# A change to a kernel

A Trainium2 kernel in raw Bass. Each change is traced through the code before it is run; then its result is given, and at the end why.

## The kernel

This version passes the check below. Parts that the changes do not touch are left out, as marked.

~~~python
from contextlib import ExitStack
import concourse.bass as bass
from concourse import mybir
F32 = mybir.dt.float32
F32R = mybir.dt.float32r
BF16 = mybir.dt.bfloat16
F16 = mybir.dt.float16
I32 = mybir.dt.int32
ALU = mybir.AluOpType
ACT = mybir.ActivationFunctionType
AX_X = mybir.AxisListType.X
ds = bass.ds
P = 128
B, T, C = 2, 2048, 256
TOK = B * T
E, TOPK = 8, 2
FF, SF = 256, 512
KC = C // P
KS = SF // P
TIMES = 256
STEP = B * TIMES
NSTEP = T // TIMES
# ... lines 23 to 25 left out
WALL = 2 * FF + C
TILES = TOK * TOPK // P + E - 1
# ... lines 28 to 30 left out
PIECE = 256
NPIECE = T // PIECE
# ... lines 33 to 48 left out
def at_least(eng, sem, value):
    if isinstance(value, int) and value <= 0:
        return
    eng.wait_ge(sem, value)
class Own:
    def __init__(self, eng, sem):
        self.eng, self.sem, self.n = eng, sem, 0
# ... lines 56 to 64 left out
    def __init__(self, eng, sem, at, per, done=0):
        self.eng, self.sem, self.base, self.per, self.n = eng, sem, at.i * per + done, per, 0
# ... lines 67 to 76 left out
def build(nc, x, decay, first, wvr, wo, gate_w, gate_b, w_all, w_first, b_all, ws13, bs1, bs3, ws2, out):
# ... lines 78 to 80 left out
    nw_d = nc.dram_tensor("first_rows", (2 * E, 2 * FF), F32, kind="Internal").ap()
    y_d = nc.dram_tensor("expert_rows", (TILES * P, C), F32, kind="Internal").ap()
    with ExitStack() as kept:
        def sb(name, shape, dt, stack=kept, side=None):
            return stack.enter_context(nc.sbuf_tensor(name, shape, dt, side=side))
        ident = sb("ident", [P, P], F32)
        slots = sb("slots", [P, TOPK, NT], I32)
        gates = sb("gates", [P, TOPK, NT], F32)
        tile_tok = sb("tile_tok", [P, TILES], I32)
        tile_exp = sb("tile_exp", [P, TILES], I32)
# ... lines 91 to 94 left out
        with ExitStack() as experts:
            y = [sb(f"y{b}", [P, 2, C], F32, experts, "right") for b in range(2)]
            firsts1 = sb("firsts1", [P, 2, KC, PIECE], F32, experts, "right")
            w_hi = sb("w_hi", [P, E, KC, WALL], F32R, experts, "right")
            w_lo = sb("w_lo", [P, E, KC, WALL], F32R, experts, "right")
# ... lines 100 to 108 stand in the diff
            vr_hi, vr_lo = (sb(f"vr_{s}", [P, KC, 2 * C], F32R) for s in ("hi", "lo"))
            col_hi0 = sb("col_hi0", [P, KC, STEP], F32R)
            col_lo0 = sb("col_lo0", [P, KC, STEP], F32R)
# ... lines 112 to 117 left out
            raw_vr = sb("raw_vr", [P, KC, 2 * C], F32, experts, "right")
            rows_hi = sb("rows_hi", [P, Q, C], F32R, experts, "right")
            experts_sync, experts_gpsimd, experts_tensor, experts_scalar, experts_vector, over = run_experts(
                nc, kept, placed, xn_d, y_d, y, y_stored, firsts1, coef_stored, tab_d, vec_tf, vec_td, ident, tile_tok, tile_exp, w_hi, w_lo,
                        terms, (rows, rows_hi, gT, rows_b), (raw_vr, vr_hi, vr_lo), (col0, col_hi0, col_lo0),
# ... lines 123 to 130 left out
        with nc.Block() as block:
# ... lines 132 to 151 left out
            @block.vector
            def _(dve):
                route_vector(dve)
# ... lines 155 to 161 stand in the diff
        def bank(name, shape):
            return ctx.enter_context(nc.psum_tensor(name, shape, F32))
# ... lines 164 to 170 stand in the diff
        SOON = 4
        w_parts = [w[:].rearrange("p e k n -> p (e k) n") for w in (w_hi, w_lo)]
        maps = [sb(f"map{n}", [P, NT * E], F32) for n in range(7)]
# ... lines 174 to 178 left out
        early = sb("early", [P, 1], F32)
        gw = sb("gw", [P, KC, E], F32)
        gb = sb("gb", [E, 1], F32)
        w_neg = sb("w_neg", [P // 2, 2 * FF], F32)
        first_r = sb("first_r", [P // 2, 2 * FF], F32R)
        pick_e = sb("pick_e", [P // 2, E], F32R)
        off127 = sb("off127", [P, 1], F32)
        ones_f = sb("ones_f", [P, P], F32)
        dense = sb("dense", [P, NT, E], F32)
        behind = sb("behind", [P, NT], F32)
        before_f = sb("before_f", [P, P], F32)
        ones = sb("ones", [P, P], BF16)
        before = sb("before", [P, P], BF16)
# ... lines 192 to 214 left out
        after = [t[:].rearrange("p q c -> p (q c)").bitcast(F16) for t in xin]
# ... lines 216 to 232 left out
        ps_w = [ps_G[0][:], ps_G[1][:]] + [ps_L[b][:].rearrange("p q n -> p (q n)") for b in range(2)]
        s_const = sem("s_const")
        s_pool = sem("s_pool")
        s_small = sem("s_small")
        s_xin = [sem(f"s_xin{b}") for b in range(NX)]
# ... lines 238 to 244 stand in the diff
        s_negl = sem("s_negl")
        s_neg = sem("s_neg")
        s_negd = sem("s_negd")
# ... lines 248 to 251 left out
        s_whi = sem("s_whi")
        s_wlo = sem("s_wlo")
# ... lines 254 to 264 left out
        s_xout = [sem(f"s_xout{b}") for b in range(NN)]
        s_Tout = sem("s_Tout")
        s_terms = sem("s_terms")
# ... lines 268 to 278 left out
        s_tok = sem("s_tok")
# ... lines 280 to 283 left out
        def store_columns(sp, i):
            sp.wait_ge(s_xT, i + 1)
            sp.dma_start(xT_d[:, i, :], xT[i][:].rearrange("p k n -> p (k n)")).then_inc(s_Tout, 16)
        def less_first(pool, i):
            e, k = divmod(i, KC)
            index = lane_i[:, e:e + 1] if k == 0 else row_of1[:, e:e + 1]
            pool.wait_ge(s_w[i], 16)
            pool.sem_inc(s_lgo, 1)
            pool.indirect_dma_start(
                out=w_parts[1][:, i, 0:2 * FF].bitcast(F32), out_offset=None, in_=nw_d,
                in_offset=bass.IndirectOffsetOnAxis(ap=index, axis=0), compute_op=ALU.add
            ).then_inc(s_less[i], 16)
        def made_hi(act, i):
            act.wait_ge(s_dif, i + 1)
            nc.scalar.activation(w_parts[1][:, i, 0:2 * FF].bitcast(F32), ps_w[i % 4], ACT.Copy).then_inc(s_low, 1)
# ... lines 299 to 316 stand in the diff
                for b in range(B):
                    sp.dma_start(xin[a.buf(NX)][:, b * HALF:(b + 1) * HALF, :],
                                 xv[ds(a.i, 1), :, b, :, :].rearrange("o p h c -> p (o h) c")
                                 ).then_inc(s_xin[a.buf(NX)], 16)
            def load_w(i):
                sp.dma_start(w_parts[1][:, i, :].bitcast(F32), wv[ds(i, 1)].rearrange("o p n -> p (o n)")
# ... lines 323 to 334 left out
            def step(a):
# ... lines 336 to 338 left out
                for b in range(B):
                    sp.dma_start(xnv[ds(a.i, 1), :, b, :, :].rearrange("o p h c -> p (o h) c"),
                                 xn[a.buf(NN)][:, b * HALF:(b + 1) * HALF, 1:C + 1]
                                 ).then_inc(s_xout[a.buf(NN)], 16)
# ... lines 343 to 348 left out
        def gpsimd(pool):
# ... lines 350 to 353 left out
            own.mark(nc.gpsimd.memset(ident[:], 0.0))
            own.wait()
            nc.gpsimd.affine_select(out=ident[:], in_=ident[:], compare_op=ALU.not_equal, fill=1.0,
# ... lines 357 to 359 left out
            nc.gpsimd.iota(lane_i[:], pattern=[[1, P]], base=0, channel_multiplier=0).then_inc(s_const, 1)
# ... lines 361 to 367 left out
            nc.gpsimd.memset(terms[:], 0.0).then_inc(s_terms, 1)
            pool.wait_ge(s_terms, 1)
            nc.gpsimd.memset(terms[:, :, 3 * E:3 * E + 2], 1.0).then_inc(s_terms, 1)
            pool.wait_ge(s_negl, 32)
            nc.gpsimd.tensor_scalar(w_neg[:], w_neg[:], -1.0, None, ALU.mult).then_inc(s_neg, 1)
# ... lines 373 to 377 left out
            for i in range(MADE, E * KC):
                less_first(pool, i)
        def scalar(act):
# ... lines 381 to 388 left out
            def step(a, more=True):
# ... lines 390 to 392 left out
                nc.scalar.activation(xT[a.i][:, 0, :], ps_T[a.buf(2)][0][:], ACT.Copy)
                nc.scalar.activation(xT[a.i][:, 1, :], ps_T[a.buf(2)][1][:], ACT.Copy).then_inc(s_xT, 1)
                if a.i > 0:
                    logit(a.plus(-1))
            def split(i):
                split_hi(act, i)
# ... lines 399 to 401 left out
            for i in range(NSTEP - 1):
                step(At(0, i, NSTEP))
                if i == 4:
                    act.wait_ge(s_neg, 1)
                    nc.scalar.activation(first_r[:], w_neg[:], ACT.Copy).then_inc(s_firsts, 1)
            def exps(n, first_step, last_step):
                t = slice(first_step * Q, last_step * Q)
                act.wait_ge(s_shift, n + 1)
                nc.scalar.activation(score[:, t], work[:, t], ACT.Exp).then_inc(s_exp, 1)
            nc.scalar.activation(early[0:E, :], gb[:], ACT.Exp)
            exps(0, 0, EARLY)
            step(At(0, NSTEP - 1, NSTEP), False)
            logit(At(0, NSTEP - 1, NSTEP))
            exps(1, EARLY, NSTEP)
            act.wait_ge(s_second, 2)
# ... lines 417 to 430 stand in the diff
                at_least(pe, s_xT, a.i - 1)
                for k in range(KC):
                    for q in range(Q):
                        mm = nc.tensor.transpose(ps_T[a.buf(2)][k][:, q * P:(q + 1) * P],
                                                 xn[a.buf(NN)][:, q, k * P:(k + 1) * P], ident[:])
# ... lines 436 to 443 left out
            def back(a):
# ... lines 445 to 447 left out
                for q in range(Q):
                    mm = nc.tensor.transpose(ps_logit[a.i][:, q, :], gated[a.buf(2)][:, q * P:(q + 1) * P],
                                             ident[:])
# ... lines 451 to 460 left out
            def less(i):
                e, k = divmod(i, KC)
                pe.wait_ge(s_w[i], 16)
                if i >= 4:
                    pe.wait_ge(s_low, i - 3)
                rows = P if k == 0 else P - 1
# ... lines 467 to 483 stand in the diff
                pe.wait_ge(s_hotd, n + 1)
                for g in range(BATCH):
                    mm = nc.tensor.matmul(ps_tok, hot_in[n % 2][:, :, g], hot_tok[n % 2][:, :, g],
# ... lines 487 to 492 stand in the diff
            nc.vector.tensor_copy(lane_b[:], lane_i[:, :, None].broadcast_to([P, P, BATCH]))
            nc.vector.tensor_copy(tok_b[:], tok_i[:])
# ... lines 495 to 497 left out
            nc.vector.tensor_scalar(off127[:], row[:], float(P - 1), float(E), ALU.is_ge, ALU.mult
                                    ).then_inc(s_off, 1)
# ... lines 500 to 505 stand in the diff
            nc.vector.memset(keep[:], 1.0)
            nc.vector.tensor_copy(before[:], before_f[:]).then_inc(s_mask, 1)
# ... lines 508 to 524 left out
            def norm(a):
# ... lines 526 to 530 left out
                at_least(dve, s_xout[a.buf(NN)], a.uses(NN) * 32)
                for q in range(Q):
                    ins = nc.vector.tensor_scalar(xn[a.buf(NN)][:, q, 0:C], xin[a.buf(NX)][:, q, :],
                                                  mv[a.buf(2)][:, q, 0:1], rstd[a.buf(2)][:, q:q + 1],
                                                  ALU.subtract, ALU.mult)
# ... lines 536 to 548 left out
            def choose(n, first_step, last_step):
# ... lines 550 to 555 left out
                ins = nc.vector.tensor_tensor(work[:, t], logits[:, t], wide(red[:, t]), ALU.subtract)
                ins.then_inc(s_shift, 1)
                dve.wait_ge(s_shift, n + 1)
                own.link(nc.vector.scalar_tensor_tensor(
                    out=work2[:, t], in0=work[:, t], scalar=0.0,
                    in1=desc[:, None, :].broadcast_to([P, count, E]), op0=ALU.is_equal, op1=ALU.mult))
                own.link(nc.vector.tensor_reduce(red[:, t], work2[:, t], AX_X, ALU.max))
                own.link(nc.vector.tensor_tensor(hot[0][:, t], work2[:, t], wide(red[:, t]), ALU.is_equal))
                own.link(nc.vector.scalar_tensor_tensor(out=left[:, t], in0=hot[0][:, t], scalar=-3e38,
                                                        in1=work[:, t], op0=ALU.mult, op1=ALU.add))
# ... lines 566 to 568 left out
                own.link(nc.vector.tensor_tensor(work2[:, t], work2[:, t],
                                                 desc[:, None, :].broadcast_to([P, count, E]), ALU.mult))
# ... lines 571 to 574 left out
            def share(n, first_step, last_step):
# ... lines 576 to 580 left out
                own.mark(nc.vector.tensor_tensor(score[:, t], score[:, t],
                                                 gates[:, 0, t][:, :, None].broadcast_to([P, count, E]), ALU.mult))
# ... lines 583 to 585 left out
            nc.vector.tensor_tensor(first_r[32:P // 2, :], w_neg[32:P // 2, :], first_r[32:P // 2, :].bitcast(F32),
                                    ALU.subtract).then_inc(s_firsts, 1)
# ... lines 588 to 596 left out
            own.link(nc.vector.tensor_tensor_scan(out=filled[:].rearrange("p e j -> p (e j)"),
                                                  data0=keep[:].rearrange("p e j -> p (e j)"),
                                                  data1=ps_cnt[:, 1, :], initial=0.0,
                                                  op0=ALU.mult, op1=ALU.add))
            own.link(nc.vector.tensor_tensor(place[:], filled[:], total, ALU.subtract))
# ... lines 602 to 606 left out
            own.link(nc.vector.tensor_tensor_scan(out=last[:], data0=ones_f[:, 0:E], data1=ntile[:],
                                                  initial=0.0, op0=ALU.mult, op1=ALU.add))
            nc.vector.tensor_copy(last_b[:], last[:])
            own.link(nc.vector.tensor_tensor(start[:], last[:], ntile[:], ALU.subtract))
            own.link(nc.vector.scalar_tensor_tensor(out=place[:], in0=start[:, :, None].broadcast_to([P, E, NT]),
                                                    scalar=float(P), in1=place[:], op0=ALU.mult, op1=ALU.add))
            for k in range(TOPK):
                own.link(nc.vector.tensor_tensor(work2[:], hot[k][:], place[:].rearrange("p e j -> p j e"),
                                                 ALU.mult))
# ... lines 616 to 623 left out
            for n in range(PAIRS // BATCH):
# ... lines 625 to 637 left out
                if n == 5:
                    own.wait()
                    nc.vector.tensor_copy(tile_exp[:], exp_f[:])
# ... lines 641 to 646 left out
                nc.vector.tensor_tensor(hot_tok[n % 2], hot_tile[n % 2][:],
                                        tok_b[:, tj:tj + BATCH][:, None, :].broadcast_to([P, TILES, BATCH]),
                                        ALU.mult).then_inc(s_hotd, 1)
            dve.wait_ge(s_terms, 2)
            nc.vector.tensor_tensor(dense[:], score, mask[:].rearrange("p e j -> p j e"), ALU.mult
                                    ).then_inc(s_terms, 1)
            dve.wait_ge(s_gate, 1)
            nc.vector.tensor_tensor(gates[:, 1, :], gates[:, 1, :], gates[:, 0, :], ALU.mult)
            dve.wait_ge(s_hotmm, PAIRS // BATCH)
# ... lines 656 to 668 stand in the diff
        def sb(name, shape, dt):
            return ctx.enter_context(nc.sbuf_tensor(name, shape, dt))
        def bank(name, shape):
# ... lines 672 to 679 stand in the diff
        is_lo = sb("is_lo", [P, 3], F32)
        NG = 4
        xg = [sb(f"xg{b}", [P, 2, C], F32) for b in range(NG)]
        x_hi = [sb(f"x_hi{b}", [P, 2, KC, P], F32R) for b in range(2)]
        x_lo = [sb(f"x_lo{b}", [P, 2, KC, P], F32R) for b in range(2)]
        act1 = sb("act1", [P, 2, FF], F32)
        hid = sb("hid", [P, 2, FF], F32)
# ... lines 687 to 689 left out
        s_b = sb("s_b", [P, KC, PIECE + 1], F32)
# ... lines 691 to 700 left out
        ps_g = [bank(f"ps_g{b}", [P, 2, 2 * FF]) for b in range(2)]
# ... lines 702 to 704 left out
        c_gath = [sem(f"c_gath{b}") for b in range(NG)]
# ... lines 706 to 735 left out
        t_dif = sem("t_dif")
        t_carry = sem("t_carry")
# ... lines 738 to 745 left out
        def tiles(a):
            return 1 if a == 0 else 2
        def first_tile(a):
            return max(0, 2 * a - 1)
        assert TILES == 2 * DUOS - 1
        LAST_V = NPIECE - 1
        def sync(sp):
            def store(a):
                n = tiles(a)
                sp.wait_ge(c_yc, a + 1)
                t = first_tile(a)
# ... lines 757 to 766 left out
            sp.wait_ge(s_tok, 1)
            for a in range(DUOS + 1):
# ... lines 769 to 771 left out
                if r == 2 and v < NPIECE:
                    store_decay(v)
                if r == (2 if v == NPIECE else 3) and 0 < v <= NPIECE:
                    store_coef(v - 1)
                if A_COLS <= a < A_COLS + NSTEP:
                    store_columns(sp, a - A_COLS)
                if a == A_LOADS:
                    sp.wait_ge(s_Tout, NSTEP * 16)
# ... lines 780 to 785 left out
                if a == 4 * LAST_V + 1:
                    sp.wait_ge(t_sides, NPIECE)
                    sp.dma_start(raw_vr[:], wvr).then_inc(c_vr, 16)
                if a == 4 * LAST_V + 4:
                    assert (LAST_V - 1) % 2 == 0
                    sp.wait_ge(coef_stored, LAST_V * 16)
                    sp.dma_start(col0[:].rearrange("p k n -> p (k n)"), columns).then_inc(c_col, 16)
            sp.wait_ge(t_est, NPIECE * 16)
            sp.wait_ge(c_ld, len(loads) * 16)
        def gpsimd(pool):
            def gather(a):
                b, n = a % NG, tiles(a)
                at_least(pool, c_tx, a - NG + 1)
                for t in range(n):
                    pool.sem_inc(c_go, 1)
                    pool.indirect_dma_start(
                        out=xg[b][:, t, :], out_offset=None, in_=xn_d[:, :],
                        in_offset=bass.IndirectOffsetOnAxis(ap=tile_tok[:, first_tile(a) + t:first_tile(a) + t + 1], axis=0)
                    ).then_inc(c_gath[b], 16)
            def denominator(v):
                own = OwnIn(pool, t_pool, At(0, v, NPIECE), 2)
# ... lines 807 to 810 left out
                own.link(nc.gpsimd.tensor_tensor(den[:], f[:, 0], s_b[:, :, 0:PIECE], ALU.mult))
                own.link(nc.gpsimd.tensor_tensor(den[:], den[:], f[:, 1], ALU.add))
                own.close()
                nc.gpsimd.tensor_scalar(den[:], den[:], 1e-6, 2.0, ALU.add, ALU.mult).then_inc(t_den, 1)
            def factors(v):
                f = firsts[v % 2]
                pool.wait_ge(t_rec, v + 1)
                nc.gpsimd.tensor_tensor(f, f, den[:, None].broadcast_to([P, 2, KC, PIECE]),
                                        ALU.mult).then_inc(t_coef, 1)
            def low_rows():
                pool.wait_ge(c_rhi, 1)
                pool.wait_ge(c_mask, 4)
                nc.gpsimd.tensor_scalar(rows[:], rows[:], is_lo[:, 1:2], None, ALU.mult)
                nc.gpsimd.tensor_scalar(rows_hi[:], rows_hi[:].bitcast(F32), is_lo[:, 2:3], None, ALU.mult
# ... lines 825 to 827 left out
            def cut(n, parts):
                raw, hi, lo = parts
                pool.wait_ge(c_whi, n + 1)
                nc.gpsimd.tensor_tensor(lo[:], raw[:], hi[:].bitcast(F32), ALU.subtract).then_inc(c_wlo, 1)
            pool.wait_ge(s_tok, 1)
            for stored in s_xout:
                pool.wait_ge(stored, NSTEP // len(s_xout) * 32)
# ... lines 835 to 843 stand in the diff
                    gather(a + AHEAD)
                if a == A_ZERO:
                    pool.wait_ge(s_Tout, NSTEP * 16)
# ... lines 847 to 850 left out
                if r == 1 and v == NPIECE:
                    cut(0, vr)
                if r == (1 if v == NPIECE else 2) and 0 < v <= NPIECE:
                    factors(v - 1)
                if r == 3 and v < NPIECE:
                    denominator(v)
        def tensor(pe):
            def experts(a):
                _, values = nc.values_load_multi_w_load_instructions(
                    tile_exp[0:1, first_tile(a):first_tile(a) + tiles(a)], engines=[mybir.EngineType.PE],
                    min_val=0, max_val=E - 1)
                return values
            def turn_x(a):
                pe.wait_ge(c_gath[a % NG], sum(tiles(u) for u in range(a % NG, a + 1, NG)) * 16)
                at_least(pe, c_xlo, a)
                for t in range(tiles(a)):
                    for k in range(KC):
                        mm = nc.tensor.transpose(ps_x[:, t, k, :], xg[a % NG][:, t, k * P:(k + 1) * P], ident[:])
                mm.then_inc(c_tx, 1)
            def three(out, hi, lo, e, cols, last):
                for k in range(KC):
                    for n, (x, w) in enumerate([(hi, w_hi), (hi, w_lo), (lo, w_hi)]):
                        mm = nc.tensor.matmul(out, x[:, k, :],
                                              w[:, ds(e, 1), k, cols].rearrange("p o n -> p (o n)"),
                                              start=(k == 0 and n == 0), stop=(last and k == KC - 1 and n == 2))
# ... lines 876 to 883 stand in the diff
                    mm = three(ps_g[a % 2][:, t, :], x_hi[a % 2][:, t], x_lo[a % 2][:, t], es[t],
                               slice(0, 2 * FF), True)
                mm.then_inc(c_g, 1)
            def turn_h(a):
                pe.wait_ge(c_h, a + 1)
                at_least(pe, c_hlo, a)
                for t in range(tiles(a)):
                    for k in range(KC):
                        mm = nc.tensor.transpose(ps_h[:, t, k, :], hid[:, t, k * P:(k + 1) * P], ident[:])
                mm.then_inc(c_th, 1)
            def down(a, es):
# ... lines 895 to 898 left out
                for t in range(tiles(a)):
                    mm = three(ps_y[a % 2][:, t, :], h_hi[a % 2][:, t], h_lo[a % 2][:, t], es[t],
                               slice(2 * FF, WALL), True)
# ... lines 902 to 908 stand in the diff
                                         terms[:, i * Q:(i + 1) * Q, :].rearrange("p q n -> p (q n)"), ident[:])
                if i % 4 == 3:
# ... lines 911 to 913 left out
            es[0] = experts(0)
            up(0, es[0])
            turn_x(2)
            es[1] = experts(1)
            up(1, es[1])
            for a in range(DUOS):
                if a + 2 < DUOS:
                    es[a + 2] = experts(a + 2)
# ... lines 922 to 929 left out
        def scalar(act):
            def cut_x(a):
                if a >= DUOS:
                    return
                n = tiles(a)
                act.wait_ge(c_tx, a + 1)
                at_least(act, c_g, a - 1)
                nc.scalar.activation(x_hi[a % 2][:, 0:n], ps_x[:, 0:n], ACT.Copy).then_inc(c_xhi, 1)
            def silu(a):
                if a >= DUOS:
                    return
                n = tiles(a)
                act.wait_ge(c_g, a + 1)
                at_least(act, c_h, a)
                nc.scalar.activation(act1[:, 0:n, :], ps_g[a % 2][:, 0:n, 0:FF], ACT.Silu
                                     ).then_inc(c_silu, 1)
            def cut_h(a):
                n = tiles(a)
                act.wait_ge(c_th, a + 1)
                at_least(act, c_y, a - 1)
                nc.scalar.activation(h_hi[a % 2][:, 0:n], ps_h[:, 0:n], ACT.Copy).then_inc(c_hhi, 1)
            def result(a):
                n = tiles(a)
                act.wait_ge(c_y, a + 1)
                at_least(act, y_stored[a % 2], a // 2 * 16)
                nc.scalar.activation(y[a % 2][:, 0:n, :], ps_y[a % 2][:, 0:n, :], ACT.Copy).then_inc(c_yc, 1)
            def halves(v):
                f = firsts[v % 2]
                act.wait_ge(t_dif, v + 1)
# ... lines 959 to 964 left out
            def exps(v):
                f = firsts[v % 2]
                act.wait_ge(t_sides, v + 1)
                nc.scalar.activation(decay[:], decay[:], ACT.Exp, scale=-1.0).then_inc(t_exp, 1)
                if v == 0:
                    act.wait_ge(t_feed, 2)
                for c in range(KC):
                    nc.scalar.activation(f[:, 0, c, :], f[:, 0, c, :], ACT.Exp, scale=-1.0, bias=feed[:, c:c + 1])
                nc.scalar.activation(f[:, 1], f[:, 1], ACT.Exp, scale=-1.0).then_inc(t_exp_f, 1)
            act.wait_ge(s_tok, 1)
            for h in range(2):
                act.wait_ge(c_turn, h + 1)
                nc.scalar.activation(gT[:, 4 * h:4 * h + 4, :].rearrange("p j n -> p (j n)"),
# ... lines 978 to 995 stand in the diff
                if r == 0 and 0 < v < NPIECE:
                    halves(v)
                if a == A_HI:
                    act.wait_ge(c_rows, 16 * Q)
                    act.wait_ge(c_zero, 1)
                    nc.scalar.activation(rows_hi[:], rows[:], ACT.Copy).then_inc(c_rhi, 1)
                if a == DUOS - 4:
                    act.wait_ge(c_vr, 16)
                    nc.scalar.activation(vr[1][:], raw_vr[:], ACT.Copy).then_inc(c_whi, 1)
                if a == DUOS - 2:
                    act.wait_ge(c_col, 16)
                    nc.scalar.activation(col[1][:], col0[:], ACT.Copy).then_inc(c_whi, 1)
            result(DUOS - 1)
        def vector(dve):
            def cut_x(a):
                if a >= DUOS:
                    return
                n = tiles(a)
                dve.wait_ge(c_xhi, a + 1)
                at_least(dve, c_g, a - 1)
                nc.vector.tensor_tensor(x_lo[a % 2][:, 0:n], ps_x[:, 0:n], x_hi[a % 2][:, 0:n].bitcast(F32),
                                        ALU.subtract).then_inc(c_xlo, 1)
            def hidden(a):
                if a >= DUOS:
                    return
                n = tiles(a)
                dve.wait_ge(c_silu, a + 1)
                at_least(dve, c_th, a)
                nc.vector.tensor_tensor(hid[:, 0:n, :], ps_g[a % 2][:, 0:n, FF:2 * FF], act1[:, 0:n, :],
                                        ALU.mult).then_inc(c_h, 1)
            def cut_h(a):
                n = tiles(a)
                dve.wait_ge(c_hhi, a + 1)
                at_least(dve, c_y, a - 1)
                nc.vector.tensor_tensor(h_lo[a % 2][:, 0:n], ps_h[:, 0:n], h_hi[a % 2][:, 0:n].bitcast(F32),
                                               ALU.subtract).then_inc(c_hlo, 1)
            def grown(v):
                own = OwnIn(dve, t_own, At(0, v, NPIECE), 2)
                if v == 0:
                    own.n += 1
                else:
                    own.link(nc.vector.tensor_copy(s_p[:, :, 0:1], s_p[:, :, PIECE:PIECE + 1]))
                for c in range(KC):
                    ins = nc.vector.tensor_tensor_scan(out=s_p[:, c, 1:PIECE + 1],
                                                       data0=grow[:, c:c + 1].broadcast_to([P, PIECE]),
                                                       data1=zero[:].broadcast_to([P, PIECE]),
                                                       initial=s_p[:, c, 0:1], op0=ALU.add, op1=ALU.add)
                own.link(ins)
                own.close()
            def differences(v):
                at_least(dve, t_sides, v)
                for n, vec in enumerate((vec_tf, vec_td)):
                    for c in range(KC):
                        ins = nc.vector.scalar_tensor_tensor(out=dif[:, n, c, :], in0=s_p[:, c, 0:PIECE],
                                                             scalar=vec[:, c:c + 1], in1=s_p[:, c, 0:PIECE],
                                                             op0=ALU.add, op1=ALU.subtract)
                ins.then_inc(t_dif, 1)
            def scan_b(v):
                dve.wait_ge(t_exp, v + 1)
                if v > 0:
                    dve.wait_ge(t_den, v)
                    nc.vector.tensor_copy(s_b[:, :, 0:1], s_b[:, :, PIECE:PIECE + 1]).then_inc(t_carry, 1)
                    dve.wait_ge(t_carry, v + 1)
                for c in range(KC):
                    ins = nc.vector.tensor_tensor_scan(out=s_b[:, c, 1:PIECE + 1], data0=decay[:, c, :],
                                                       data1=one[:].broadcast_to([P, PIECE]), initial=s_b[:, c, 0:1],
                                                       op0=ALU.mult, op1=ALU.add)
                ins.then_inc(t_bb, 1)
# ... lines 1064 to 1070 left out
            def low_mask():
# ... lines 1072 to 1076 left out
                own.link(nc.vector.tensor_tensor(is_lo[:, 1:2], is_lo[:, 1:2], is_lo[:, 0:1], ALU.subtract))
                own.mark(nc.vector.tensor_scalar(is_lo[:, 2:3], is_lo[:, 1:2], -2.0, 1.0, ALU.mult, ALU.add))
            dve.wait_ge(s_tok, 1)
            dve.wait_ge(s_terms, 5)
# ... lines 1081 to 1084 left out
            nc.vector.tensor_scalar(grow[:], vec_td[:], 0.0, None, ALU.max).then_inc(t_own, 1)
            dve.wait_ge(t_own, 1)
            nc.vector.tensor_scalar(feed[:], vec_td[:], -10000.0, None, ALU.add).then_inc(t_feed, 1)
# ... lines 1088 to 1102 stand in the diff
                if a == DUOS - 1:
                    dve.wait_ge(c_whi, 2)
                    nc.vector.tensor_tensor(col[2][:], col[0][:], col[1][:].bitcast(F32), ALU.subtract
# ... lines 1106 to 1126 stand in the diff
                if r == 3 and v < LAST_V:
                    differences(v + 1)
                if a == A_ZERO + 2:
                    low_mask()
        return sync, gpsimd, tensor, scalar, vector, (c_y, c_yc, c_wlo, c_gT, c_rowsb)
def mix(nc, kept, over, x, xT_d, y_d, y_stored, coef_stored, tab_d, out, slots, gates, vr_hi, vr_lo, raw_s13, raw_o, raw_s2,
        col0, col_hi0, col_lo0, vec_b1, vec_b3, gT, rows_b):
    with ExitStack() as ctx:
        def sb(name, shape, dt):
            return ctx.enter_context(nc.sbuf_tensor(name, shape, dt))
        def bank(name, shape):
            return ctx.enter_context(nc.psum_tensor(name, shape, F32))
        def sem(name):
            return kept.enter_context(nc.semaphore(name))
        s13_hi, s13_lo = (sb(f"s13_{s}", [P, KC, 2 * SF], F32R) for s in ("hi", "lo"))
        o_hi, o_lo = (sb(f"o_{s}", [P, KC, C], F32R) for s in ("hi", "lo"))
        s2_hi, s2_lo = (sb(f"s2_{s}", [P, KS, C], F32R) for s in ("hi", "lo"))
# ... lines 1144 to 1165 left out
        ps_w = [bank(f"ps_w{b}", [P, STEP]) for b in range(4)]
# ... lines 1167 to 1198 left out
        LAST = At(NSTEP // 2 - 1, 1, 2)
# ... lines 1200 to 1207 left out
        def sync(sp):
# ... lines 1209 to 1232 left out
            def step(a, first, left):
                if isinstance(a.i, int) and a.i == 1:
                    sp.wait_ge(coef_stored, NPIECE * 16)
# ... lines 1236 to 1349 left out
        def scalar(act):
            def cut_x(a):
                act.wait_ge(b_xT[a.buf(2)], (a.uses(2) + a.buf(2)) * 16)
                at_least(act, b_z, a.i * KS - KS)
                nc.scalar.activation(x_hi[a.buf(2)][:], xT[a.buf(2)][:], ACT.Copy).then_inc(b_xhi, 1)
# ... lines 1355 to 1364 left out
            def silu(a, m):
                act.wait_ge(b_z, a.i * KS + m + 1)
                at_least(act, b_h, a.i * KS + m - 1)
                nc.scalar.activation(act1[m % 2][:], ps_w[m % 2 * 2][:], ACT.Silu, bias=vec_b1[:, m:m + 1]
                                     ).then_inc(b_silu, 1)
            def cut_s(a, m):
                act.wait_ge(b_h, a.i * KS + m + 1)
                at_least(act, b_o, a.i * Q)
                nc.scalar.activation(s_hi[:, m, :], hid[m % 2][:], ACT.Copy).then_inc(b_shi, 1)
# ... lines 1374 to 1392 left out
            for raw, hi, _ in splits:
                nc.scalar.activation(hi[:], raw[:], ACT.Copy).then_inc(b_whi, 1)
            steps(act, step)
        def vector(dve):
# ... lines 1397 to 1430 left out
            def experts(a, g):
# ... lines 1432 to 1450 left out
            def cut_x(a):
                dve.wait_ge(b_xhi, a.i)
                at_least(dve, b_z, a.i * KS - KS)
                nc.vector.tensor_tensor(x_lo[a.buf(2)][:], xT[a.buf(2)][:], x_hi[a.buf(2)][:].bitcast(F32),
                                        ALU.subtract).then_inc(b_xlo, 1)
            def cut_a(a):
                dve.wait_ge(b_ahi, a.i + 1)
                nc.vector.tensor_tensor(a_lo[:], rw[:].rearrange("p k b t -> p k (b t)"), a_hi[:].bitcast(F32),
                                        ALU.subtract).then_inc(b_alo, 1)
            def hidden(a, m):
# ... lines 1461 to 1463 left out
                nc.vector.scalar_tensor_tensor(out=hid[m % 2][:], in0=ps_w[m % 2 * 2 + 1][:],
                                               scalar=vec_b3[:, m:m + 1], in1=act1[m % 2][:],
                                               op0=ALU.add, op1=ALU.mult).then_inc(b_h, 1)
# ... lines 1467 to 1503 left out
            for n, (raw, hi, lo) in enumerate(splits):
                dve.wait_ge(b_whi, n + 1)
                nc.vector.tensor_tensor(lo[:], raw[:], hi[:].bitcast(F32), ALU.subtract).then_inc(b_wlo, 1)
# ... lines 1507 to 1547 left out
~~~

## The check

Each version is built for the chip and then run in the instruction-level simulator with its race detector on. The run must end, and the outputs must be finite and agree with the reference within bounds. A version can fail by a data race, a semaphore race, a deadlock, NaN or inf, wrong values, a read of memory that it has not written, or a refusal by the build. The simulator fills memory that was never written with NaN and refuses most reads of bytes that still belong to an earlier tile.

## Change 1, to the kernel above

~~~diff
--- before.py
+++ after.py
@@ -100,9 +100,10 @@
             terms = sb("terms", [P, NT, TERMS], F32, experts, "right")
             lane_i = sb("lane_i", [P, P], I32, experts, "right")
             row_of1 = sb("row_of1", [P, E], I32, experts, "right")
+            minus = sb("minus", [P, P], F32R, experts, "right")
             route_sync, route_gpsimd, route_tensor, route_scalar, route_vector, placed = route(
                 nc, kept, x, first, decay, vec_tf, vec_td, gate_w, gate_b, w_all, w_first, nw_d, xn_d, xT_d, ident, slots, gates,
-                  tile_tok, tile_exp, w_hi, w_lo, terms, lane_i, row_of1)
+                  tile_tok, tile_exp, w_hi, w_lo, terms, lane_i, row_of1, minus)
             raw_s13 = sb("raw_s13", [P, KC, 2 * SF], F32)
             raw_s2 = sb("raw_s2", [P, KS, C], F32)
             raw_o = sb("raw_o", [P, KC, C], F32)
@@ -155,7 +156,7 @@
                 experts_vector(dve)
                 mix_vector(dve)
 def route(nc, kept, x, first, decay, vec_tf, vec_td, gate_w, gate_b, w_all, w_first, nw_d, xn_d, xT_d, ident, slots, gates,
-          tile_tok, tile_exp, w_hi, w_lo, terms, lane_i, row_of1):
+          tile_tok, tile_exp, w_hi, w_lo, terms, lane_i, row_of1, minus):
     with ExitStack() as ctx:
         def sb(name, shape, dt):
             return ctx.enter_context(nc.sbuf_tensor(name, shape, dt))
@@ -164,7 +165,7 @@
         def sem(name):
             return kept.enter_context(nc.semaphore(name))
         NX, NN = 4, 4
-        MADE, LAST, HIGH, LOW = 8, 12, 14, 4
+        MADE, BOTH, HIGH, LOW = 8, 6, 15, 8
         xT = [sb(f"xT{b}", [P, KC, STEP], F32) for b in range(NSTEP)]
         xin = [sb(f"xin{b}", [P, Q, C], F32) for b in range(NX)]
         xn = [sb(f"xn{b}", [P, Q, C + 1], F32) for b in range(NN)]
@@ -238,7 +239,8 @@
         s_w = [sem(f"s_w{i}") for i in range(E * KC)]
         s_less = {i: sem(f"s_less{i}") for i in range(MADE, E * KC)}
         s_dif = sem("s_dif")
-        s_plo = sem("s_plo")
+        s_dlo = sem("s_dlo")
+        s_both = sem("s_both")
         s_low = sem("s_low")
         s_firsts = sem("s_firsts")
         s_negz = sem("s_negz")
@@ -299,18 +301,17 @@
             act.wait_ge(s_low, i + 1)
             nc.scalar.activation(w_parts[0][:, i, :], w_parts[1][:, i, :].bitcast(F32), ACT.Copy
                                  ).then_inc(s_whi, 1)
+        def made_lo(act, i):
+            act.wait_ge(s_dlo, i + 1)
+            nc.scalar.activation(w_parts[1][:, i, 0:2 * FF], ps_w[i % 4], ACT.Copy).then_inc(s_both, 1)
         def split_hi(act, i):
             act.wait_ge(s_less[i], 16)
             nc.scalar.activation(w_parts[0][:, i, :], w_parts[1][:, i, :].bitcast(F32), ACT.Copy
                                  ).then_inc(s_whi, 1)
         def split_lo(dve, i):
             dve.wait_ge(s_whi, i + 1)
-            hi, lo = (w[:, i, :] for w in w_parts)
+            hi, lo = (w[:, i, 2 * FF if i < BOTH else 0:WALL] for w in w_parts)
             nc.vector.tensor_tensor(lo, lo.bitcast(F32), hi.bitcast(F32), ALU.subtract).then_inc(s_wlo, 1)
-        def pool_lo(pool, i):
-            pool.wait_ge(s_whi, i + 1)
-            hi, lo = (w[:, i, :] for w in w_parts)
-            nc.gpsimd.tensor_tensor(lo, lo.bitcast(F32), hi.bitcast(F32), ALU.subtract).then_inc(s_plo, 1)
         def sync(sp):
             def load_x(a):
                 at_least(sp, s_xn, a.i - NX + 1)
@@ -417,14 +418,17 @@
             nc.scalar.activation(gates[:, 1, :], behind[:], ACT.Exp).then_inc(s_gate, 1)
             for i in range(MADE):
                 made_hi(act, i)
-            for i in range(MADE, HIGH - 2):
+            for i in range(MADE, 12):
                 split(i)
+            for i in range(3):
+                made_lo(act, i)
+                split(12 + i)
             act.wait_ge(s_terms, 3)
             for n in (0, 2):
                 ins = nc.scalar.activation(terms[:, :, n * E:(n + 1) * E].bitcast(F32R), dense[:], ACT.Copy)
             ins.then_inc(s_terms, 1)
-            for i in range(HIGH - 2, HIGH):
-                split(i)
+            for i in range(3, BOTH):
+                made_lo(act, i)
         def tensor(pe):
             def turn(a):
                 pe.wait_ge(s_xn, a.i + 1)
@@ -467,17 +471,24 @@
                 nc.tensor.matmul(ps_w[i % 4], ident[:], w_parts[1][:, i, 0:2 * FF].bitcast(F32), start=True, stop=False)
                 nc.tensor.matmul(ps_w[i % 4][0:rows, :], pick_e[:, e:e + 1].broadcast_to([P // 2, rows]), first_r[:],
                                  start=False, stop=True).then_inc(s_dif, 1)
+            def rest(i):
+                pe.wait_ge(s_low, min(MADE, i + 5))
+                at_least(pe, s_both, i - 3)
+                pe.wait_ge(s_whi, i + 1)
+                nc.tensor.matmul(ps_w[i % 4], ident[:], w_parts[1][:, i, 0:2 * FF].bitcast(F32), start=True, stop=False)
+                nc.tensor.matmul(ps_w[i % 4], minus[:], w_parts[0][:, i, 0:2 * FF], start=False, stop=True
+                                 ).then_inc(s_dlo, 1)
             pe.wait_ge(s_firsts, 2)
             pe.wait_ge(s_Lg, NSTEP)
             pe.wait_ge(s_Lc, NSTEP - 1)
-            for i in range(4):
+            for i in range(2):
                 less(i)
             pe.wait_ge(s_mask, 3)
             nc.tensor.matmul(ps_cnt[:, 0, :], before[:], mask[:].rearrange("p e j -> p (e j)"),
                              start=True, stop=True)
             nc.tensor.matmul(ps_cnt[:, 1, :], ones[:], mask[:].rearrange("p e j -> p (e j)"),
                              start=True, stop=True).then_inc(s_cnt, 1)
-            for i in range(4, MADE):
+            for i in range(2, MADE - 1):
                 less(i)
             for n in range(PAIRS // BATCH):
                 pe.wait_ge(s_hot, n + 1)
@@ -487,6 +498,12 @@
                                           start=(n == 0 and g == 0),
                                           stop=(n == PAIRS // BATCH - 1 and g == BATCH - 1))
                 mm.then_inc(s_hotmm, 1)
+                if n == 0:
+                    less(MADE - 1)
+                if n in (2, 4, 6):
+                    rest(n // 2 - 1)
+            for i in range(3, BOTH):
+                rest(i)
         def vector(dve):
             dve.wait_ge(s_const, 6)
             nc.vector.tensor_copy(lane[:], lane_i[:]).then_inc(s_lane, 1)
@@ -500,6 +517,7 @@
             dve.wait_ge(s_off, 1)
             nc.vector.tensor_scalar(row_of1[:], lane[:, 0:E], off127[:], None, ALU.add).then_inc(s_row1, 1)
             nc.vector.tensor_copy(ones[:], ones_f[:])
+            nc.vector.tensor_scalar(minus[:], ident[:], -1.0, None, ALU.mult)
             nc.vector.tensor_tensor(pick_e[:], ident[0:P // 2, 0:E], ident[0:P // 2, 32:32 + E], ALU.add)
             for b in range(NN):
                 nc.vector.memset(xn[b][:, :, C:C + 1], 1.0)
@@ -656,13 +674,13 @@
             own.link(nc.vector.tensor_scalar(tok_f[:], ps_tok, float(TOK // 2), None, ALU.add))
             nc.vector.tensor_scalar(tile_tok[:], tok_f[:], 0.0, float(TOK - 1), ALU.max, ALU.min
                                     ).then_inc(s_tok, 1)
-            for i in range(LOW):
-                split_lo(dve, i)
             dve.wait_ge(s_terms, 4)
             nc.vector.tensor_tensor(terms[:, :, E:2 * E], dense[:], terms[:, :, 0:E], ALU.subtract
                                     ).then_inc(s_terms, 1)
-        return sync, gpsimd, tensor, scalar, vector, (s_tok, s_xout, s_terms, s_Tout, (s_wlo, s_plo, s_low, MADE, LAST),
-                                                   (HIGH, LOW), (split_hi, split_lo, store_columns, pool_lo))
+            for i in range(LOW):
+                split_lo(dve, i)
+        return sync, gpsimd, tensor, scalar, vector, (s_tok, s_xout, s_terms, s_Tout, (s_wlo, s_both, BOTH),
+                                                   (HIGH, LOW), (split_hi, split_lo, store_columns))
 def run_experts(nc, kept, placed, xn_d, y_d, y, y_stored, firsts1, coef_stored, tab_d, vec_tf, vec_td, ident, tile_tok, tile_exp,
                 w_hi, w_lo, terms, bias, vr, col, loads, b_all, wvr, columns):
     with ExitStack() as ctx:
@@ -672,8 +690,8 @@
             return ctx.enter_context(nc.psum_tensor(name, shape, F32))
         def sem(name):
             return kept.enter_context(nc.semaphore(name))
-        s_tok, s_xout, s_terms, s_Tout, (s_wlo, s_plo, s_low, MADE, LAST), (HIGH, LOW), route_parts = placed
-        split_hi, split_lo, store_columns, pool_lo = route_parts
+        s_tok, s_xout, s_terms, s_Tout, (s_wlo, s_both, BOTH), (HIGH, LOW), route_parts = placed
+        split_hi, split_lo, store_columns = route_parts
         raw_vr, col0 = vr[0], col[0]
         rows, rows_hi, gT, rows_b = bias
         row32 = sb("row32", [P, 1], I32)
@@ -835,9 +853,6 @@
             AHEAD = NG + 2
             for a in range(AHEAD):
                 gather(a)
-                if a >= NG:
-                    for i in range(LAST + 2 * (a - NG), LAST + 2 * (a - NG) + 2):
-                        pool_lo(pool, i)
             for a in range(DUOS):
                 v, r = divmod(a, 4)
                 if a + AHEAD < DUOS:
@@ -876,8 +891,7 @@
                 return mm
             def up(a, es):
                 if first_tile(a) < E:
-                    pe.wait_ge(s_wlo, min(LAST, KC * (first_tile(a) + tiles(a))))
-                    at_least(pe, s_plo, KC * min(E, first_tile(a) + tiles(a)) - LAST)
+                    pe.wait_ge(s_wlo, KC * min(E, first_tile(a) + tiles(a)))
                 pe.wait_ge(c_xlo, a + 1)
                 at_least(pe, c_h, a - 1)
                 for t in range(tiles(a)):
@@ -902,7 +916,7 @@
                 mm.then_inc(c_y, 1)
             es = {}
             pe.wait_ge(s_tok, 1)
-            pe.wait_ge(s_low, MADE)
+            pe.wait_ge(s_both, BOTH)
             pe.wait_ge(s_terms, 5)
             for i in range(NSTEP):
                 mm = nc.tensor.transpose(ps_y[i // 4][:].rearrange("p t c -> p (t c)")[:, i % 4 * P:(i % 4 + 1) * P],
@@ -978,18 +992,19 @@
                                      ps_y[h][:].rearrange("p t c -> p (t c)"), ACT.Copy).then_inc(c_gT, 1)
             cut_x(0)
             cut_x(1)
-            silu(0)
             for i in range(HIGH, E * KC):
                 split_hi(act, i)
+            silu(0)
             cut_x(2)
             for a in range(DUOS):
                 v, r = divmod(a, 4)
                 silu(a + 1)
                 cut_h(a)
                 cut_x(a + 3)
-                if a == 0:
+                if a == 2:
                     halves(0)
-                if r == 1 and v < NPIECE:
+                    exps(0)
+                if r == 1 and 0 < v < NPIECE:
                     exps(v)
                 if a > 0:
                     result(a - 1)
@@ -1088,15 +1103,14 @@
             dve.wait_ge(t_feed, 1)
             nc.vector.tensor_scalar(feed[:], feed[:], 10000.0, 0.0, ALU.add, ALU.min).then_inc(t_feed, 1)
             dve.wait_ge(t_carry, 1)
-            for i in range(LOW, MADE + 1):
-                split_lo(dve, i)
+            split_lo(dve, 8)
             cut_x(0)
+            split_lo(dve, 9)
             cut_x(1)
+            split_lo(dve, 10)
             hidden(0)
-            grown(0)
-            split_lo(dve, MADE + 1)
+            split_lo(dve, 11)
             cut_x(2)
-            differences(0)
             for a in range(DUOS):
                 v, r = divmod(a, 4)
                 hidden(a + 1)
@@ -1106,21 +1120,29 @@
                                             ).then_inc(c_wlo, 1)
                 cut_h(a)
                 cut_x(a + 3)
-                if a == 0:
-                    for i in range(MADE + 2, LAST):
+                if a < 2:
+                    for i in range(12 + 2 * a, 14 + 2 * a):
                         split_lo(dve, i)
+                if a == 1:
+                    grown(0)
+                    differences(0)
+                if a == 2:
+                    dve.wait_ge(t_dif, 1)
+                    grown(1)
+                if a == 3:
+                    scan_b(0)
                 if r == 0 and 0 < v <= NPIECE:
                     invert(v - 1, 0)
                     invert(v - 1, 1)
                 if r == 1:
-                    if v < LAST_V:
+                    if 0 < v < LAST_V:
                         grown(v + 1)
                     if 0 < v <= NPIECE:
                         invert(v - 1, 2)
                     if v == NPIECE:
                         invert(v - 1, 3)
                 if r == 2:
-                    if v < NPIECE:
+                    if 0 < v < NPIECE:
                         scan_b(v)
                     if 0 < v < NPIECE:
                         invert(v - 1, 3)
~~~

### Trace

1. The hunks, in order.
 - `minus` [P,P] F32R is added on the right side (512 B per partition) and passed to `route`.
 - Constants go from MADE 8, LAST 12, HIGH 14, LOW 4 to MADE 8, BOTH 6, HIGH 15, LOW 8.
 - `s_plo` goes; `s_dlo` and `s_both` come.
 - `made_lo` is new; `split_lo` takes columns 512:768 for i < 6; `pool_lo` goes.
 - ACT tail: splits 8..11, then made_lo 0..2 interleaved with splits 12..14, then terms, then made_lo 3..5.
 - PE: `rest` is new, and `less` is redistributed around `ps_cnt` and the hot loop.
 - DVE: writes `minus`; the terms subtract precedes split_lo 0..7.
 - Experts: pool_lo calls go; `up` waits only on `s_wlo`; the entry wait is `s_both`; piece 0 work (halves, exps, grown, differences, scan_b) moves later; split_lo 8..15 are spread.

2. Is `minus` legal and written before PE reads it? DVE writes it from `ident` after `dve.wait_ge(s_const, 6)`. PE waits `s_firsts` 2. One of those increments is DVE's `first_r[32:...]` subtract, later on the same queue, which the Trainium skill's VectorE page calls strict FIFO. The other is ACT's single increment, so 2 needs both. The tile is F32R, rounded by its writer, and `w_parts[0]` is written as F32R by ACT.

3. PSUM reuse in `ps_w[i % 4]`. less(4..7) last fill banks 0..3, and made_hi(i+4) empties bank i. rest(0) waits `s_low` 5, rest(1) 6, rest(2) 7, rest(3) 8, each exactly i+5. rest(4) reuses bank 0 after rest(0): `at_least(pe, s_both, 1)`. rest(5) waits `s_both` 2. The counts cover every reader.

4. Could `ps_tok` or `ps_cnt` share a bank with `ps_w`? Their declarations are left out. Before the change, less(4..7) were issued right ahead of hot group 0 with no `s_low` wait covering made_hi(7), and `ps_w` fills a whole bank (512 fp32). Likewise less(2) and less(3) stood ahead of `ps_cnt` with no wait for their reads. Sharing would have destroyed data there. So less(7) or rest(0) starting a group in the middle of the hot accumulation clears has_written bits only in another bank.

5. Bytes of `w_parts[1][:, i, 0:512]`, i < 6. PE in `rest` reads them after `s_whi` i+1, so made_hi's write and the high copy's read are done. ACT's made_lo overwrites after `s_dlo` i+1, so PE has finished. DVE's split_lo(0..5) touches only 512:768 of both tensors, after `s_whi`. For i = 6, 7 split_lo takes 0:768 and no rest exists. Nothing overlaps unordered.

6. Values: ident times w, plus minus times hi, gives w − hi in fp32. `start=True` on the first and `start=False` on the second put the difference in one group covering 128 partitions and 512 columns, one bank. ACT writes it F32R, the dtype DVE's subtract produced. Both operands hold finite data by then.

7. Route deadlock question. ACT now waits for `s_dlo` 3 before `s_terms` 3. `s_dlo` 3 comes after hot group n=6, which needs DVE's `s_hotd` 7. DVE's loop needs `s_hotmm`, and its later `s_gate` comes from ACT before made_hi. less(7) at n=0 needs `s_low` 4, from made_hi(0..3), which need less(0..3). rest(0) needs made_hi(4). ACT's splits 8..11 need Pool's less_first only. Does n=6 exist? PAIRS is 64, the code has `n == 5`, and BATCH slices must divide 32 tiles, so there are 8 groups or more. rest(3..5) and made_lo(3..5) alternate without a cycle. DVE's `s_terms` 4 wait follows `s_tok`, and ACT supplies it after made_lo(2) and split 14.

8. Entry to experts. PE waits `s_both` 6, after every `ps_w` read. ACT's earlier `s_low` increments precede it on its queue, so the dropped `s_low` 8 wait is covered. Low columns 0:512 of parts 0..5 are also ready for `up`.

9. `s_wlo` order: route 0..7; then 8, 9, 10, 11; a=0 gives 12, 13; a=1 gives 14, 15. Each part occurs once, in order. `up` waits are 2, 6, 10, 14, 16. up(2)'s 10 is met before `cut_x(1)`. up(3) already needs cut_x(3), and splits 12, 13 follow it with `s_whi` 14 from route. up(4) needs 16: split_lo(15) follows cut_x(4) in DVE trip 1 and waits `s_whi` 16, from ACT's split_hi(15) ahead of silu(0). PE loop lines 922-929 are left out; since up(a) needs `c_xlo` a+1 anyway, these splits trail an event PE already needs, with no PE input of their own.

10. Waits lost with `pool_lo`: Pool's `s_whi` 13..16, after gather(4). Did they order Pool's later writes over `dense`, which ACT reads? gather(4) itself waits `c_tx` 1, and PE turned x only after `s_terms` 5. The replacement order is there already.

11. Piece 0. DVE a=1: grown(0) then differences(0). grown ends with `own.link(ins)`; link must wait after marking, since within grown the scans read what the linked copy wrote. t_own: 1 from `grow`, 2 from grown(0); grown(1) at a=2 has base 2 and reaches 3, 4. Its s_p writes follow `dve.wait_ge(t_dif, 1)`. ACT a=2: halves(0) has `t_dif` 1 and exps(0) has `t_sides` 1 and `t_feed` 2. DVE a=3: scan_b(0) waits `t_exp` 1, then differences(1) waits `t_sides` 1. None is missing or doubled: grown(2) comes at a=5, scan_b(1) at a=6, exps(1) at a=5, halves(1) at a=4.

12. Consumers of piece 0. Sync's store_decay(0) at a=2 can block until ACT trip 2. ACT up to there runs result(0), and result(1) after exps; both wait for zero stores. Pool's denominator(0) at a=3 waits for scan_b(0), in DVE trip 3, which needs gathers up to 6, issued before. invert(0,0) at a=4 comes later. No cycle; the inner waits of halves and store_decay are left out.

13. Space: 512 B more on the right side. Many shapes are left out, so no total can be formed; this stays open, as does one net extra semaphore.

14. Weighing: no printed line shows a fault. The riskiest new access is made_lo overwriting `w_parts[1]` and PE's reuse of `ps_w`, closed by `act.wait_ge(s_dlo, i + 1)` and by `pe.wait_ge(s_low, min(MADE, i + 5))` with `at_least(pe, s_both, i - 3)`. What remains is the unseen SBUF total and the unseen waits around piece 0. The forecast is a pass.

Verdict before the run: it passes the check (chance of passing: 82 in 100).

### Result

The version passed the check. It also gave the right result on a Trainium2 chip.

## Why change 1 passed

A near version failed with a data race:

~~~text
RaceCondition: Single-core race (core 0)
WRITE(s_b) without proper synchronization with prior op READ(minus) which is PE instruction #206, but this WRITE is only synchronized with PE instructions through #200.
Prior Instruction I-1423 :  PE Matmult out=[dt.float32@ps_G1_set:[[512, 128], [1, 512]]] in=[dt.float32r@w_hi_set+3840:[[12288, 128], [1, 512]], dt.float32r@minus_set:[[128, 128], [1, 128]]] start_tensor_calc=False stop_tensor_calc=True tile_size=(128, 128) tile_position=(0, 0)  update:S[s_dlo]++1
Current Instruction I-8107 : DVE Memset out=[dt.float32@s_b_set:[[514, 128], [257, 2]]] mode=Const constant=0  update:S[t_carry]++1
~~~

From that version to this one:

~~~diff
--- before.py
+++ after.py
@@ -101,7 +101,8 @@
             lane_i = sb("lane_i", [P, P], I32, experts, "right")
             row_of1 = sb("row_of1", [P, E], I32, experts, "right")
+            minus = sb("minus", [P, P], F32R, experts, "right")
             route_sync, route_gpsimd, route_tensor, route_scalar, route_vector, placed = route(
                 nc, kept, x, first, decay, vec_tf, vec_td, gate_w, gate_b, w_all, w_first, nw_d, xn_d, xT_d, ident, slots, gates,
-                  tile_tok, tile_exp, w_hi, w_lo, terms, lane_i, row_of1)
+                  tile_tok, tile_exp, w_hi, w_lo, terms, lane_i, row_of1, minus)
             raw_s13 = sb("raw_s13", [P, KC, 2 * SF], F32)
             raw_s2 = sb("raw_s2", [P, KS, C], F32)
@@ -156,5 +157,5 @@
                 mix_vector(dve)
 def route(nc, kept, x, first, decay, vec_tf, vec_td, gate_w, gate_b, w_all, w_first, nw_d, xn_d, xT_d, ident, slots, gates,
-          tile_tok, tile_exp, w_hi, w_lo, terms, lane_i, row_of1):
+          tile_tok, tile_exp, w_hi, w_lo, terms, lane_i, row_of1, minus):
     with ExitStack() as ctx:
         def sb(name, shape, dt):
@@ -183,5 +184,4 @@
         first_r = sb("first_r", [P // 2, 2 * FF], F32R)
         pick_e = sb("pick_e", [P // 2, E], F32R)
-        minus = sb("minus", [P, P], F32R)
         off127 = sb("off127", [P, 1], F32)
         ones_f = sb("ones_f", [P, P], F32)
@@ -1128,4 +1128,5 @@
                     differences(0)
                 if a == 2:
+                    dve.wait_ge(t_dif, 1)
                     grown(1)
                 if a == 3:
~~~

The easiest place to break was the lifetime of `minus`. PE reads it in `rest(3)` to `rest(5)`, after the hot loop. DVE, however, enters the experts part on `dve.wait_ge(s_tok, 1)`, which follows only the token matmuls.

The near version allocated `minus` with `route`'s own `sb`, on a stack that closes when `route` returns. `run_experts` could then place `s_b` on the same bytes.

Its message shows this. PE #206 reads `w_hi_set+3840`, which is 5 × 768, so part 5, and it updates `s_dlo`: this is `rest(5)`, into `ps_G1` (5 % 4 = 1). The DVE memset of `s_b` was synchronized only through PE #200. The six instructions #201 to #206 are likely the two matmuls of each of `rest(3..5)`.

The passing version allocates `minus = sb("minus", [P, P], F32R, experts, "right")` and passes it to `route`. The `experts` stack outlives `route`, so `s_b` cannot get those bytes while that stack is open. The rule that different names on shared bytes need an order comes from the message; the lifetimes come from the code.

The near version also lacked `dve.wait_ge(t_dif, 1)` before `grown(1)`, which rewrites the `s_p` that `differences(0)` reads. Whether that missing wait alone would fail the check is not shown (not run).

The trace in hindsight. Steps 3, 5, 8 and 9 hold when recounted: `s_low` 5 to 8, `s_both` 1 and 2, and `up` waits 2, 6, 10, 14, 16. Step 11 found the second risk and closed it with `dve.wait_ge(t_dif, 1)`.

No step reasons falsely about the order, but step 2 cites the wrong page: the strict FIFO of VectorE's queue is stated on the Trainium skill's TensorE and PSUM pages, not on its VectorE page. The main gap is that steps 1 and 2 noted the right side and the first write of `minus`, but no step asked who takes its bytes after `route`. Step 14 therefore ranked `ps_w` and `made_lo` as riskiest, away from the place where the near version broke.

Steps 7 and 12 rested partly on left-out lines, among them PAIRS, BATCH and the inner waits of `halves` and `store_decay`. The pass settles the open doubts on SBUF space, the extra semaphore and the piece 0 waits for this build.

To carry over. When a change lets an engine read a scratch tile after the event that releases the next phase, check which stack owns the tile and whether the next phase's first writer of those bytes waits for that last read.
